# A change to a kernel

A Trainium2 kernel in raw Bass. Each change is traced through the code before it is run; then its result is given, and at the end why.

## The inputs

From the reference program:

~~~python
kernel_name = 'mk_conv_attn_hybrid_d2_conv_nchw384_r2_b14d8f'
~~~

The reference program's inputs, by name, type and shape:

~~~text
x: float32 [4, 192, 32, 32]
L0_conv_x_proj_weight: float32 [4, 38, 192]
L0_conv_dt_projs_weight: float32 [4, 192, 6]
L0_conv_dt_projs_bias: float32 [4, 192]
L0_conv_A_logs: float32 [768, 16]
L0_conv_Ds: float32 [768]
L0_conv_ln_weight: float32 [192]
L0_conv_ln_bias: float32 [192]
L1_attn_qkv_w: float32 [576, 192]
L1_attn_qkv_b: float32 [576]
L1_attn_proj_w: float32 [192, 192]
L1_attn_proj_b: float32 [192]
L1_attn_bias_table: float32 [19, 12]
L1_ffn_gate_w: float32 [192, 4]
L1_ffn_gate_b: float32 [4]
L1_ffn_w1: float32 [4, 192, 768]
L1_ffn_b1: float32 [4, 768]
L1_ffn_w2: float32 [4, 768, 192]
L1_ffn_b2: float32 [4, 192]
~~~

## The kernel

This version passes the check below. Parts that the changes do not touch are left out, as marked.

~~~python
from contextlib import ExitStack
import concourse.bass as bass
from concourse import mybir
F32 = mybir.dt.float32
BF16 = mybir.dt.bfloat16
ALU = mybir.AluOpType
ACT = mybir.ActivationFunctionType
AX = mybir.AxisListType
NB = 4
D = 192
HC = 96
HH = WW = 32
L = HH * WW
CH = 512
K = 4
# ... lines 16 to 18 left out
DD = 8
# ... lines 20 to 22 left out
TILES = HC // DD
UNITS = 2 * K
# ... lines 25 to 27 left out
EXPERTS = 4
HID = 768
# ... lines 30 to 35 stand in the diff
def head_rows(s, b, qk, part, hg):
    lo = D * qk + 4 * DH * hg
# ... lines 38 to 40 left out
        self.eng, self.sem, self.n = eng, sem, 0
# ... lines 42 to 47 left out
def prepare(nc, w, s):
    with ExitStack() as ctx:
        def sb(name, shape, dt=F32):
            return ctx.enter_context(nc.sbuf_tensor(name, shape, dt))
        sems = []
        def sem(name):
            sems.append(nc.alloc_semaphore(name))
            return sems[-1]
# ... lines 56 to 62 left out
        mean = sb("mean", [HC, 2 * NB])
# ... lines 64 to 75 left out
        with nc.Block() as block:
# ... lines 77 to 84 left out
            def _(act):
# ... lines 86 to 103 left out
                for q in range(NB, 2 * NB):
                    nc.scalar.activation(s.X[:, q // 2, q % 2, :], s.X[:, q // 2, q % 2, :], ACT.Identity,
                                         bias=shift[:, q:q + 1], scale=rstd[:, q:q + 1])
# ... lines 107 to 110 left out
            def _(pool):
                pool.memset(s.eps5[:], 1e-5).then_inc(gp, 1)
                own = 1
                def step(ins):
# ... lines 115 to 229 left out
def scan(nc, w, s):
    with ExitStack() as ctx:
        def sb(name, shape, dt=F32):
            return ctx.enter_context(nc.sbuf_tensor(name, shape, dt))
        def sem(name):
            return ctx.enter_context(nc.semaphore(name))
        HR, DR, UR, RR = 8, 4, 4, 4
# ... lines 237 to 248 left out
        decay = sb("decay", [128, DR, L])
# ... lines 250 to 253 left out
        psU = ctx.enter_context(nc.psum_tensor("psU", [128, UR, CH], F32))
        psY = ctx.enter_context(nc.psum_tensor("psY", [128, 2, CH], F32))
        psP = ctx.enter_context(nc.psum_tensor("psP", [128, 2, CH], F32))
# ... lines 257 to 263 left out
        scan_done = sem("scan_done")
# ... lines 265 to 267 left out
        z_proj, z_taken = sem("z_proj"), sem("z_taken")
# ... lines 269 to 271 left out
        row_proj, row_taken = sem("row_proj"), sem("row_taken")
        hi_ready, rest_ready = sem("hi_ready"), sem("rest_ready")
        mid_ready, lo_ready = sem("mid_ready"), sem("lo_ready")
        xt_half = sem("xt_half")
        dtu_begun, turn_seen = sem("dtu_begun"), sem("turn_seen")
# ... lines 277 to 282 stand in the diff
            return p, f, r, p + 2 * r
        def source(nb, p):
# ... lines 285 to 287 left out
        def unit_ahead(b, ui):
            return ((b + 1) % NB,) if ui == UNITS - 1 else (b,), (ui + 1) % UNITS
# ... lines 290 to 293 left out
        def made(t):
            return POOL_TILES.index(t) + 1
        def rep_slot(ui, j):
            return (3 * ui + j) % RR
        def rep_count(b, ui, j):
            return b * (16 * 3 * UNITS // RR) + (16 * ((3 * ui + j) // RR) + 16)
        def decay_of(t, r):
            if t in POOL_TILES:
                banks = psU[:, 2 * t % UR:2 * t % UR + 2, :]
                return banks[:, ::-1, :] if r else banks
# ... lines 304 to 309 stand in the diff
                pe.sem_inc(scan_done, S0)
                pe.sem_inc(summed, 2 + START)
                for first in (y_taken, hc_ready):
                    pe.sem_inc(first, START)
# ... lines 314 to 317 left out
                def z_side(q, b, ui):
# ... lines 319 to 323 left out
                    if q == 0:
                        pe.wait_ge(row_taken, b * 4 + (2 if ui < 3 else 4 if ui < 7 else 6))
                        if p:
                            pe.wait_ge(xt_half, b * 2 + 2)
                    project(psP[0:HC, c, :], s.w_dt[:, k, h, HC * f:HC * f + HC], source(nb, p)(h, CH * c), h, z_proj)
                def row_side(q, b, ui, n):
# ... lines 330 to 333 left out
                    if q == 8:
                        pe.wait_ge(z_taken, n * 2 + 4)
                        if p:
                            pe.wait_ge(xt_half, b * 2 + 2)
                    project(psP[0:4 * N, c, :], s.w_bc[:, p, h, :], source(nb, p)(h, CH * c), h, row_proj)
                def sum_states(n, ui, pair, r, trip, c, first=None):
                    if c == 0:
                        if trip == 0 and r == 0:
                            pe.wait_ge(y_taken, pair + (1 + START))
                        pe.wait_ge(hc_ready, n * TILES + (TILES + 3 * trip + 3 + START))
# ... lines 344 to 350 left out
                for c in range(2):
                    for h in range(2):
                        project(psP[0:4 * N, c, :], s.w_bc[:, 0, h, :], source(0, 0)(h, CH * c), h, row_proj)
                pe.wait_ge(row_taken, 2)
                for c in range(2):
                    for h in range(2):
                        project(psP[0:HC, c, :], s.w_dt[:, 0, h, 0:HC], source(0, 0)(h, CH * c), h, z_proj)
                pe.wait_ge(z_taken, 2)
                for c in range(2):
                    sum_states(-1, UNITS - 1, -1, 1, 1, c, first=1)
                with pe.Fori(0, NB, 1) as b:
                    for ui in range(UNITS):
                        n = b * UNITS + ui
                        pair = b * (UNITS // 2) + ui // 2
# ... lines 365 to 367 left out
                        for t in range(TILES):
                            nq = t // NBLK
                            for c in range(2):
                                q = 2 * t + c
                                g = n * (2 * TILES) + q
                                pos = c if r == 0 else 1 - c
                                if t not in POOL_TILES:
                                    pe.wait_ge(scan_done, g + (S0 - UR + 1))
                                    pe.matmul(psU[:, q % UR, :], s.b_sel[:, r, nq, :],
# ... lines 377 to 380 left out
                                if t % 3 == 1:
                                    if t >= 7:
                                        sum_states(n, ui, pair, r, t // 3 - 2, c)
                                    elif r:
# ... lines 385 to 393 stand in the diff
                    p, f, r, k = order(nu)
                    if t in (1, 2):
                        c = t - 1
                        cs = slice(CH * c, CH * c + CH)
                        bias = s.cols[:, COL_DTB + 2 * k + f:COL_DTB + 2 * k + f + 1]
# ... lines 399 to 402 left out
                        nc.scalar.activation(dt[:, cs], psP[0:HC, c, :], ACT.Relu, bias=bias)
                        nc.scalar.activation(soft[:, cs], psP[0:HC, c, :], ACT.Abs, bias=bias).then_inc(z_taken, 1)
                    if t == 3:
                        act.wait_ge(z_taken, n1 * 2 + 2)
                        nc.scalar.activation(soft[:], soft[:], ACT.Exp, scale=-1.0).then_inc(exp_own, 1)
                        act.wait_ge(exp_own, n1 + 1)
                        nc.scalar.activation(soft[:], soft[:], ACT.Ln, bias=s.one[0:HC, :]).then_inc(log_ready, 1)
                def row_evict(c, m):
                    act.wait_ge(row_proj, m * 2 + (c + 1))
                    nc.scalar.copy(rows[0:4 * N, CH * c:CH * c + CH], psP[0:4 * N, c, :]).then_inc(row_taken, 1)
                def row_hi(p, m):
                    act.wait_ge(row_taken, m * 2 + 2)
# ... lines 415 to 418 left out
                def row_side(t, b, ui):
                    if ui in (2, 6):
# ... lines 421 to 426 left out
                        if t == 8:
                            last = b * UNITS if p else b * UNITS + 4
                            act.wait_ge(scan_done, last * (2 * TILES) + S0)
# ... lines 430 to 433 left out
                def read_y(n, pair, b, ui):
                    p, f, r, k = order(ui)
                    if p == 0:
                        nc.scalar.activation(s.Y[:, b, f, :], s.X[:, b, f, :], ACT.Identity,
                                             scale=s.d_sum[:, f:f + 1]).then_inc(y_begun, 1)
                    act.wait_ge(summed, n * SUB + (2 * SUB + 1 + START))
                    act.wait_ge(y_added, pair + (2 + START))
                    nc.scalar.copy(y_new, psY[0:HC, :, :].rearrange("p c l -> p (c l)")).then_inc(y_taken, 1)
                nc.scalar.preload_act_table_set("natural_log_exp_and_others")
# ... lines 443 to 449 left out
                with act.Fori(0, NB, 1) as b:
                    for ui in range(UNITS):
                        n = b * UNITS + ui
                        p, f, r, k = order(ui)
                        for t in range(TILES):
# ... lines 455 to 458 left out
                            if t in POOL_TILES:
                                act.wait_ge(scan_done, n * (2 * TILES) + (2 * t + 2 - UR + S0))
                            else:
                                act.wait_ge(scan_done, n * (2 * TILES) + (2 * t + 2 - 2 * DR + S0))
                            nc.scalar.activation(decay_of(t, r), dt_rep[:, rep_slot(ui, j), :].rearrange("p (c l) -> p c l", c=2), ACT.Exp,
                                                 scale=s.a_neg[:, col:col + 1]).then_inc(decay_ready, 1)
                            z_side(t, unit_ahead(b, ui)[1], n + 1)
                            row_side(t, b, ui)
                            if t == 7 and r == 0:
                                read_y(n - 1, b * (UNITS // 2) + ui // 2 - 1, b if ui else (b + (NB - 1)) % NB, (ui - 1) % UNITS)
                            if ui == UNITS - 1 and t in (5, 6):
                                h = t - 5
                                act.wait_ge(dtu_ready, n + 1)
# ... lines 472 to 478 stand in the diff
                pool.sem_inc(du_ready, START)
                def increment(n, b, ui, t):
# ... lines 481 to 484 left out
                    if made(t) == MADE and ui % 2 == 0:
                        pool.wait_ge(y_added, b * (UNITS // 2) + (ui // 2 + 2 + START))
                        pool.sem_inc(du_begun, 1)
                    pool.wait_ge(dtu_in[rep_slot(ui, j)], rep_count(b, ui, j))
                    pool.tensor_tensor(du[:, made(t) - 1, :], dtu_rep[:, rep_slot(ui, j), :], b_rep[:], ALU.mult
                                       ).then_inc(du_ready, 1)
                def add_y(n, pair, b, ui):
# ... lines 492 to 497 left out
                    y = s.Y[:, b, f, :]
                    if p == 0:
                        pool.tensor_tensor(y, y, y_new, ALU.add).then_inc(y_added, 1)
                    else:
                        yt = y.rearrange("p (h w) -> p w h", h=HH)
                        pool.tensor_tensor(yt, yt, y_new.rearrange("p (w h) -> p w h", w=WW), ALU.add).then_inc(y_added, 1)
                pool.memset(hs[:], 0.0).then_inc(hc_ready, TILES)
                with pool.Fori(0, NB, 1) as b:
                    for ui in range(UNITS):
                        n = b * UNITS + ui
# ... lines 508 to 510 left out
                        for t in range(TILES):
# ... lines 512 to 514 left out
                            pool.wait_ge(scan_done, n * (2 * TILES) + (2 * t + 2 + S0))
                            h = hs[:, h_slot(ui, t), :]
                            pool.tensor_tensor(h, h, c_rep[:, nq, :], ALU.mult).then_inc(hc_ready, 1)
# ... lines 518 to 550 left out
            def _(v):
# ... lines 552 to 563 left out
                v.tensor_tensor(rows[R_ROWS, :], rows[B_ROWS, :], b_stack[B_ROWS, 0, :], ALU.subtract).then_inc(rest_ready, 1)
# ... lines 565 to 568 left out
                v.tensor_tensor(dt[:], dt[:], soft[:], ALU.add).then_inc(dt_ready, 1)
                v.wait_ge(dt_ready, 1)
                v.tensor_tensor(soft[:], dt[:], s.X[:, 0, 0, :], ALU.mult).then_inc(dtu_ready, 1)
# ... lines 572 to 574 left out
                with v.Fori(0, NB, 1) as b:
                    for ui in range(UNITS):
                        n = b * UNITS + ui
                        p, f, r, k = order(ui)
                        product(n, ui, 0, b)
                        for q in range(2 * TILES):
                            t = q // 2
                            g = n * (2 * TILES) + q
                            if q + 1 < 2 * TILES and (q + 1) // 2 not in POOL_TILES:
# ... lines 584 to 589 left out
                            if q % 2 == 0:
                                v.wait_ge(decay_ready, n * TILES + (t + 1))
# ... lines 592 to 595 left out
                            if q % 2:
                                v.wait_ge(scan_done, g + S0)
                            cs = slice(CH * pos, CH * pos + CH)
                            h, da, db = hs[:, h_slot(ui, t), cs], decay_of(t, r)[:, pos, :], psU[:, q % UR, :]
# ... lines 600 to 604 left out
                                init = 0.0
                            else:
# ... lines 607 to 612 stand in the diff
                    sp.dma_start(s.dt_dram[par, i], tile[:]).then_inc(done, 16)
                def spread_rows(i, par, rep, landed, ui, j):
                    src = s.dt_dram[par, i, BLK * j:BLK * j + BLK, :].unsqueeze(1).broadcast_to([BLK, 4, L])
# ... lines 616 to 620 left out
                def load_c(ui, nq):
                    p, f, r, k = order(ui)
                    src = s.bc_dram[p, 1].rearrange("(r q n) l -> r n q l", r=2, q=4)[r, nq]
                    sp.dma_start(c_rep[:, nq, :], src.unsqueeze(0).broadcast_to([BLK, 4, L])).then_inc(c_in[nq], 16)
                def load_b(ui):
                    p, f, r, k = order(ui)
                    src = s.bc_dram[p, 0].rearrange("(r q n) l -> r n q l", r=2, q=4)[r, SUB - 1]
                    sp.dma_start(b_rep[:], src.unsqueeze(0).broadcast_to([BLK, 4, L])).then_inc(b_in, 16)
                def store_c(p):
                    sp.dma_start(s.bc_dram[p].rearrange("i n l -> (i n) l"), rows[0:4 * N, :]).then_inc(c_stored, 16)
                sp.wait_ge(row_taken, 2)
# ... lines 632 to 647 left out
                with sp.Fori(0, NB, 1) as b:
                    for ui in range(UNITS):
# ... lines 650 to 652 left out
                        def c_free(nq):
                            sp.wait_ge(hc_ready, n * TILES + (3 * nq + 3 + TILES + START))
# ... lines 655 to 705 left out
def layer_norm(nc, s, src, dst, tag, after=None):
    with ExitStack() as ctx:
        def sb(name, shape, dt=F32):
            return ctx.enter_context(nc.sbuf_tensor(tag + name, shape, dt))
        def sem(name):
            return ctx.enter_context(nc.semaphore(tag + name))
# ... lines 712 to 717 left out
        centred, normed = sem("centred"), sem("normed")
        squared, log_ready, dev_ready = sem("squared"), sem("log_ready"), sem("dev_ready")
        both_ready, sq_ready = sem("both_ready"), sem("sq_ready")
        STEPS = 2 * NB
# ... lines 722 to 799 left out
def mid(nc, w, s):
    with ExitStack() as ctx:
        def sb(name, shape, dt=F32):
            return ctx.enter_context(nc.sbuf_tensor(name, shape, dt))
        def sem(name):
            return ctx.enter_context(nc.semaphore(name))
        SLOTS, RING, VRING, NORMS = 4, 4, 2, 4
        MT = 2 * D // 128
        GROUPS = 2 * MT
        NQ = GROUPS * NB
        V_OF = ((0, 1), (2,), (3,), (4, 5), (6,), (7,))
        Z = sb("Zq", [HC, 2, 2, L])
        raw = sb("raw", [HC, 2, 2, L])
# ... lines 813 to 837 left out
        sq_ready, var_ready, log_ready, dev_ready, normed = (
            sem("sq_ready"), sem("var_ready"), sem("log_ready"), sem("dev_ready"), sem("normed"))
        gelu_done, x_added = sem("gelu_done"), sem("x_added")
# ... lines 841 to 844 left out
        own_v, corner, corner_turned, corner_own, corner_taken, corner_split, corner_in = (
# ... lines 846 to 876 stand in the diff
                def load_x(b):
                    sp.dma_start(raw[:, b % 2, :, :], w.x[b].rearrange("(f p) h w -> p f (h w)", p=HC)).then_inc(x_in[b % 2], 16)
# ... lines 879 to 883 left out
                load_x(0)
                sp.dma_start(p_rows[:], w.projw.rearrange("(m p) d -> p m d", p=HC)).then_inc(p_in, 16)
                sp.dma_start(last_row[:], w.table[18:19, :].broadcast_to([19, HEADS])).then_inc(last_in, 16)
# ... lines 887 to 889 left out
                sp.dma_start(vb[:], w.qkvb[2 * D:3 * D].rearrange("(o d) -> o d", o=1).broadcast_to([128, D])).then_inc(vb_in, 16)
                load_x(1)
# ... lines 892 to 900 stand in the diff
                    sp.dma_start(s.qk_dram[b, :, 128 * m:128 * m + 128, CH * c:CH * c + CH].rearrange("a p l -> p a l"),
                                 parts[:, i % SLOTS, :, :]).then_inc(stored[i % SLOTS], 16)
                    if i == GROUPS:
                        sp.wait_ge(pool_ready, 4)
                        for k, rows in enumerate((s.first_rows, s.last_rows)):
                            for part in range(QPART):
                                sp.dma_start(rows[19 * part:19 * part + 19, :], pick[:, k, :]).then_inc(corner_in, 16)
                    if i == GROUPS + 1:
                        sp.wait_ge(corner_split, 1)
                        for k, stack in enumerate((s.corner_q, s.corner_k)):
# ... lines 911 to 913 left out
                    at = i - (GROUPS + 2)
                    if at == 0:
                        for k in range(SLOTS):
                            sp.wait_ge(stored[k], 16 * len(range(k, GROUPS, SLOTS)))
# ... lines 918 to 920 left out
                for k in range(SLOTS):
                    sp.wait_ge(stored[k], 16 * len(range(k, NQ, SLOTS)))
# ... lines 923 to 938 stand in the diff
                def low_part(i):
# ... lines 940 to 951 stand in the diff
                pool.wait_ge(pool_ready, 2)
# ... lines 953 to 1006 stand in the diff
                        t = pe.transpose(ps_v[:, g // 2, D * (g % 2) + HC * f:D * (g % 2) + HC * f + HC],
                                         p_pad[:, f, g, :, :].rearrange("p j c -> p (j c)"), s.ident[0:HC, 0:HC])
                pe.wait_ge(qb_in, 16)
                t = pe.transpose(ps_v[:, 1, D:D + MT], q_rows[:], s.ident[0:MT, 0:MT])
                t.then_inc(p_turned, 1)
                pe.wait_ge(w_taken, 1)
                pe.wait_ge(corner, 3)
# ... lines 1014 to 1033 stand in the diff
                            pe.wait_ge(q_taken, i - RING + 1)
                        for h in range(2):
# ... lines 1036 to 1038 left out
                        for j in V_OF[x]:
                            if nv >= VRING:
                                pe.wait_ge(v_taken, nv - VRING + 1)
                            for h in range(2):
                                t = pe.matmul(ps_v[:, nv % VRING, 0:D], Z[:, b % 2, h, 128 * j:128 * j + 128],
# ... lines 1044 to 1093 stand in the diff
                    nc.scalar.activation(val[:, i % SLOTS, :], ps_w[:, i % RING, :], ACT.Identity,
                                         bias=qb[:, m:m + 1], scale=scl[:, m:m + 1]).then_inc(q_taken, 1)
                    act.wait_ge(q_taken, i + 1)
                    if i >= SLOTS:
                        act.wait_ge(stored[i % SLOTS], 16 * (i // SLOTS))
# ... lines 1099 to 1120 stand in the diff
                    v.tensor_tensor(z, z, work[:, n % NORMS, 1, :].unsqueeze(1).broadcast_to([HC, 2, CH]), ALU.mult
# ... lines 1122 to 1132 stand in the diff
                v.memset(scl[:, 2:3], 1.0).then_inc(own_v, 1)
                v.wait_ge(p_in, 16)
                v.wait_ge(pool_ready, 1)
                for f in range(2):
                    v.tensor_copy(p_pad[:, f, :, :, 0:DH].rearrange("p g j c -> p (g j) c"),
# ... lines 1138 to 1145 stand in the diff
                        t = v.tensor_copy(w_qkv[:, f, 3 * HC * g:3 * HC * g + 3 * HC], ps_w[0:HC, 2 * f + g, 0:3 * HC])
                t.then_inc(w_taken, 1)
                v.wait_ge(tab_in, 16)
                v.wait_ge(last_in, 16)
                v.tensor_copy(corners[:, 0, :, :], hankel[:].rearrange("p e h -> p h e")[:, :, ::-1]).then_inc(corner, 1)
# ... lines 1151 to 1163 stand in the diff
                own = Own(v, corner_own)
                v.wait_ge(corner_turned, 1)
# ... lines 1166 to 1170 left out
                for i in range(NQ):
                    b, x = i // GROUPS, i % GROUPS
                    for j in V_OF[x]:
                        v.wait_ge(v_proj, nv + 1)
                        v.tensor_tensor(s.V[:, b, j, :, :], ps_v[:, nv % VRING, 0:D].rearrange("p (h d) -> p h d", d=DH),
                                        vb[:].rearrange("p (h d) -> p h d", d=DH), ALU.add).then_inc(v_taken, 1)
                        nv += 1
                    v.wait_ge(hi_ready, i + 1)
                    if i >= SLOTS:
# ... lines 1180 to 1188 stand in the diff
                            if part == QPART - 1:
                                m.then_inc(corner_split, 1)
                            else:
                                own(m)
                                own.wait()
                                own(v.tensor_tensor(corners[:], corners[:], corner_parts[:, :, part, :, :], ALU.subtract))
                                own.wait()
def attention(nc, w, s):
    with ExitStack() as ctx:
        def sb(name, shape, dt=F32):
            return ctx.enter_context(nc.sbuf_tensor(name, shape, dt))
        def sem(name):
            return ctx.enter_context(nc.semaphore(name))
        KQ = DH * len(Q_PARTS)
        KM = KQ + QPART
        NHG = 3
        GH = 4
        KT = L // 128
# ... lines 1207 to 1251 left out
        def ahead(qc, kt, before):
# ... lines 1253 to 1257 left out
        with nc.Block() as block:
# ... lines 1259 to 1316 left out
            def _(pe):
# ... lines 1318 to 1374 left out
                def half_of(b, hg, qc, before):
                    half = b * (2 * NHG) + (2 * hg + qc)
# ... lines 1377 to 1382 left out
                    for kt in range(KT):
                        sl = half * KT + kt
                        if kt:
                            late = (sl - 1, hg, kt - 1, half)
                        else:
                            late = (sl - 1, before[1], KT - 1, half - 1) if before else None
# ... lines 1389 to 1413 left out
                half = NB * 2 * NHG - 1
# ... lines 1415 to 1419 left out
            def _(act):
# ... lines 1421 to 1432 left out
                def half_of(b, hg, qc, before):
                    half = b * (2 * NHG) + (2 * hg + qc)
# ... lines 1435 to 1457 left out
                half = NB * 2 * NHG - 1
# ... lines 1459 to 1462 left out
            def _(v):
# ... lines 1464 to 1486 left out
                def half_of(b, hg, qc, before):
                    half = b * (2 * NHG) + (2 * hg + qc)
# ... lines 1489 to 1547 left out
def experts(nc, w, s):
    with ExitStack() as ctx:
        def sb(name, shape, dt=F32):
            return ctx.enter_context(nc.sbuf_tensor(name, shape, dt))
        def sem(name):
            return ctx.enter_context(nc.semaphore(name))
# ... lines 1554 to 1581 left out
        with nc.Block() as block:
# ... lines 1583 to 1651 left out
            def _(act):
                act.wait_ge(own, 2)
                nc.scalar.activation(pr[:], pr[:], ACT.Exp).then_inc(exp_ready, 1)
                with act.Fori(0, NB, 1) as b:
                    for c in range(2):
                        for e in range(EXPERTS):
                            n = b * (2 * EXPERTS) + (c * EXPERTS + e)
                            act.wait_ge(b1_turned, 2)
                            for i, t in enumerate(TURN):
# ... lines 1661 to 1663 left out
                                nc.scalar.activation(hid[:, e % 2, t, :], psH[:, t, :], ACT.Gelu,
                                                     bias=b1[:, HT * e + t:HT * e + t + 1]).then_inc(h_done, 1)
            @block.vector
            def _(v):
                chain = Own(v, own)
                def step(ins):
# ... lines 1670 to 1728 left out
def program(nc, ins, out):
# ... lines 1730 to 1733 left out
    with ExitStack() as ctx:
        def sb(name, shape, dt=F32):
            return ctx.enter_context(nc.sbuf_tensor(name, shape, dt))
        s = Views()
        s.Y = sb("Y", [HC, NB, 2, L])
# ... lines 1739 to 1741 left out
        s.average = sb("average", [HC, HC])
        s.sum_sel = sb("sum_sel", [128, 128])
        s.one = sb("one", [128, 1])
        s.eps5 = sb("eps5", [128, 1])
# ... lines 1746 to 1750 left out
        with ExitStack() as c2:
            def sb2(name, shape, dt=F32):
                return c2.enter_context(nc.sbuf_tensor(name, shape, dt))
# ... lines 1754 to 1762 left out
        with ExitStack() as c2:
            def sb2(name, shape, dt=F32):
                return c2.enter_context(nc.sbuf_tensor(name, shape, dt))
# ... lines 1766 to 1776 left out
        with ExitStack() as c2:
            def sb2(name, shape, dt=F32):
                return c2.enter_context(nc.sbuf_tensor(name, shape, dt))
# ... lines 1780 to 1812 left out
~~~

## The check

Each version is built for the chip and then run in the instruction-level simulator with its race detector on. The run must end, and the outputs must be finite and agree with the reference within bounds. A version can fail by a data race, a semaphore race, a deadlock, NaN or inf, wrong values, a read of memory that it has not written, or a refusal by the build. The simulator fills memory that was never written with NaN and refuses most reads of bytes that still belong to an earlier tile. The race detector takes semaphore waits and drains, with what follows from them, as order. Queue order serves between TensorE's matmuls and transposes, except in the row-tile case below; on another engine it does not order a compute instruction's write after an earlier compute instruction's read, whatever the distance. It also counts as data races, when nothing orders them, two engines on one PSUM bank and 32-partition quadrant, reads included; two matmuls from different row tiles of one tiling mode into one bank and quadrant; and two Pool instructions in which different Q7 cores both read or both write the same 16 partitions, the cores being counted from each operand's start partition. A wait on an engine's compute instruction covers its earlier compute instructions. Most reads of SBUF or PSUM bytes last written under another tensor's name are refused, padding included.

## Change 1, to the kernel above

~~~diff
--- before.py
+++ after.py
@@ -30,6 +30,7 @@
 HT = HID // 128
 TAIL = D - 128
 START = 1
+NORMED_IN_SCAN = 3
 COL_DTB, COL_DS, COL_LNW, COL_LNB, COL_Q, COL_K, COL_PB = 0, 8, 16, 18, 20, 22, 24
 NCOL = 26
 Q_PARTS, K_PARTS = [0, 0, 1, 1, 0, 2], [0, 1, 0, 1, 2, 0]
@@ -277,6 +278,9 @@
         alone, y_added, add_begun = sem("alone"), sem("y_added"), sem("add_begun")
         y_begun = sem("y_begun")
         b_in, du_ready, du_begun = sem("b_in"), sem("du_ready"), sem("du_begun")
+        t_mean, t_centred, t_squared, t_var = sem("t_mean"), sem("t_centred"), sem("t_squared"), sem("t_var")
+        t_log, t_dev, t_normed = sem("t_log"), sem("t_dev"), sem("t_normed")
+        TAIL_STEPS = 2 * NORMED_IN_SCAN
         S0 = 2 * DR + START
         def order(ui):
             p, f, r = ui // 4, ui // 2 % 2, ui % 2
@@ -304,6 +308,10 @@
             return decay[:, t % DR, :].rearrange("p (c l) -> p c l", c=2)
         def h_slot(ui, t):
             return (TILES * ui + t) % HR
+        def tail_rows(m):
+            return s.Y[:, m // 2, :, CH * (m % 2):CH * (m % 2) + CH]
+        def tail_work(m):
+            return decay[0:HC, m % DR, :].rearrange("p (f l) -> p f l", f=2)
         with nc.Block() as block:
             @block.tensor
             def _(pe):
@@ -385,9 +393,39 @@
                                         sum_states(n - 1, ui - 1, pair, 0, t // 3 + 2, c)
                                     else:
                                         sum_states(n - 1, (ui - 1) % UNITS, pair - 1, 1, t // 3 + 2, c)
-                for trip in (2, 3):
+                def tail_mean(m):
+                    if m >= 2:
+                        pe.wait_ge(t_centred, m - 1)
+                    for f in range(2):
+                        t = pe.matmul(psP[0:HC, m % 2, :], s.average[:], tail_rows(m)[:, f, :], start=(f == 0), stop=(f == 1))
+                    t.then_inc(t_mean, 1)
+                def tail_variance(m):
+                    pe.wait_ge(t_squared, m + 1)
+                    if m >= 2:
+                        pe.wait_ge(t_log, m - 1)
+                    for f in range(2):
+                        t = pe.matmul(psU[0:HC, m % 2, :], s.average[:], tail_work(m)[:, f, :], start=(f == 0), stop=(f == 1))
+                    t.then_inc(t_var, 1)
+                def last_sums(trip):
                     for c in range(2):
                         sum_states(NB * UNITS - 1, UNITS - 1, NB * UNITS // 2 - 1, 1, trip, c)
+                pe.wait_ge(z_taken, (NB * UNITS + 1) * 2)
+                pe.wait_ge(row_taken, (2 * NB + 1) * 2)
+                pe.wait_ge(y_added, (NB - 1) * (UNITS // 2) + 1 + START)
+                tail_mean(0)
+                tail_mean(1)
+                pe.wait_ge(scan_done, NB * UNITS * 2 * TILES + S0)
+                tail_mean(2)
+                tail_variance(0)
+                last_sums(2)
+                tail_mean(3)
+                tail_variance(1)
+                last_sums(3)
+                for m in range(4, TAIL_STEPS):
+                    tail_mean(m)
+                    tail_variance(m - 2)
+                tail_variance(TAIL_STEPS - 2)
+                tail_variance(TAIL_STEPS - 1)
             @block.scalar
             def _(act):
                 def z_side(t, nu, n1):
@@ -472,7 +510,30 @@
                                 nc.scalar.copy(xt[:, h, :].rearrange("p (w h) -> p w h", w=WW),
                                                s.X[:, (b + 1) % NB, h, :].rearrange("p (h w) -> p w h", h=HH)
                                                ).then_inc(xt_half, 1)
+                def tail_square(m):
+                    act.wait_ge(t_centred, m + 1)
+                    if m >= DR:
+                        act.wait_ge(t_normed, m - DR + 1)
+                    nc.scalar.activation(tail_work(m), tail_rows(m), ACT.Square).then_inc(t_squared, 1)
+                def tail_invert(m):
+                    act.wait_ge(t_var, m + 1)
+                    d = tail_work(m)[:, 0, :]
+                    nc.scalar.activation(d, psU[0:HC, m % 2, :], ACT.Ln, bias=s.eps5[0:HC, :]).then_inc(t_log, 1)
+                    act.wait_ge(t_log, m + 1)
+                    nc.scalar.activation(d, d, ACT.Exp, scale=-0.5).then_inc(t_dev, 1)
+                tail_square(0)
+                tail_square(1)
+                tail_invert(0)
+                tail_square(2)
+                tail_invert(1)
+                tail_square(3)
                 read_y(NB * UNITS - 1, NB * UNITS // 2 - 1, NB - 1, UNITS - 1)
+                for m in range(4, TAIL_STEPS):
+                    tail_invert(m - 2)
+                    tail_square(m)
+                tail_invert(TAIL_STEPS - 2)
+                tail_invert(TAIL_STEPS - 1)
+                nc.scalar.preload_act_table_set("gelu_and_others")
             @block.gpsimd
             def _(pool):
                 pool.sem_inc(y_added, 1 + START)
@@ -607,6 +668,18 @@
                                 at = CH - 1 if r == 0 else CH
                                 init = hs[:, h_slot(ui, t), at:at + 1]
                             v.tensor_tensor_scan(h, da, db, init, ALU.mult, ALU.add).then_inc(scan_done, 1)
+                for m in range(TAIL_STEPS + 2):
+                    if m < TAIL_STEPS:
+                        v.wait_ge(t_mean, m + 1)
+                        y = tail_rows(m)
+                        v.tensor_tensor(y, y, psP[0:HC, m % 2, :].unsqueeze(1).broadcast_to([HC, 2, CH]), ALU.subtract
+                                        ).then_inc(t_centred, 1)
+                    if m >= 2:
+                        v.wait_ge(t_dev, m - 1)
+                        v.wait_ge(t_centred, m - 1)
+                        y = tail_rows(m - 2)
+                        v.tensor_tensor(y, y, tail_work(m - 2)[:, 0, :].unsqueeze(1).broadcast_to([HC, 2, CH]), ALU.mult
+                                        ).then_inc(t_normed, 1)
             @block.sync
             def _(sp):
                 def store(i, par, tile, done):
@@ -846,31 +919,20 @@
             sem("own_v"), sem("corner"), sem("corner_turned"), sem("corner_own"), sem("corner_taken"),
             sem("corner_split"), sem("corner_in"))
         stored = [sem(f"stored{i}") for i in range(SLOTS)]
-        FIRST = {(0, 0): 0, (0, 1): 1, (1, 0): 2, (1, 1): 3, (0, 2): 4, (0, 3): 5}
-        for b in range(NB - 1):
-            for kind, ahead in ((0, 2), (1, 1)):
-                for c in range(2):
-                    if b + ahead < NB:
-                        FIRST[kind, 2 * (b + ahead) + c] = len(FIRST)
+        LAST = NB - 1
+        STEPS = [(1, 0), (1, 1), (1, 2), (1, 3), (0, 2 * LAST), (0, 2 * LAST + 1)] + [(1, c) for c in range(4, 2 * NB)]
+        LAUNCH = {(1, 2): -1, (1, 3): 2, (0, 2 * LAST): 3, (0, 2 * LAST + 1): 4}
+        LAUNCH.update({(1, c): GROUPS * (c // 2 - 1) + (2 if c % 2 else -1) for c in range(4, 2 * NB)})
+        GELU_AT = GROUPS * (LAST - 2) + 4
+        MEAN, VAR, CENTRE, SCALE, SQUARE, INVERT, SUM = 3, 5, 2, 4, 3, 4, 3
         def half(t, c, ring):
             return t[:, c // 2 % ring, :, CH * (c % 2):CH * (c % 2) + CH]
         def norm_out(kind, c):
             return half(Z, c, 2) if kind else half(s.Y, c, NB)
-        def norm_steps(b, x, first, second):
-            if b == 0 and x < 2:
-                second(0, 2 + x)
-            if b + 2 < NB:
-                if x < 2:
-                    first(0, 2 * (b + 2) + x)
-                if x in (2, 3):
-                    second(0, 2 * (b + 2) + x - 2)
-            if b + 1 < NB:
-                if x in (3, 4):
-                    first(1, 2 * (b + 1) + x - 3)
-                if x in (4, 5):
-                    second(1, 2 * (b + 1) + x - 4)
-        def gelu_at(b, x):
-            return b + 1 < NB and x == (0 if b else 1)
+        def at_slot(g, lag, do):
+            for n, step in enumerate(STEPS):
+                if LAUNCH.get(step) == g - lag:
+                    do(n, *step)
         with nc.Block() as block:
             @block.sync
             def _(sp):
@@ -892,9 +954,10 @@
                 for i in range(NQ):
                     b, x = i // GROUPS, i % GROUPS
                     c, m = x // MT, x % MT
-                    if x == 5 and b + 2 < NB:
-                        sp.wait_ge(x_added, 2 * (b + 1))
-                        load_x(b + 2)
+                    if i == 1:
+                        for late in (2, 3):
+                            sp.wait_ge(x_added, 2 * (late - 1))
+                            load_x(late)
                     sp.wait_ge(lo_ready, i + 1)
                     sp.wait_ge(mid_ready, i + 1)
                     sp.wait_ge(hi_ready, i + 1)
@@ -923,16 +986,14 @@
                 sp.wait_ge(corner_in, 4 * QPART * 16)
             @block.gpsimd
             def _(pool):
-                def add_halves(kind, c):
-                    n = FIRST[kind, c]
+                def add_halves(n, kind, c):
                     if n >= NORMS:
                         pool.wait_ge(normed, n - NORMS + 1)
                     if kind:
-                        pool.wait_ge(x_added, 2 * (c // 2) + 2)
+                        pool.wait_ge(x_added, c + 1)
                     y = half(s.Y, c, NB)
                     pool.tensor_tensor(work[:, n % NORMS, 0, :], y[:, 0, :], y[:, 1, :], ALU.add).then_inc(both_ready, 1)
-                def add_squares(kind, c):
-                    n = FIRST[kind, c]
+                def add_squares(n, kind, c):
                     pool.wait_ge(squared, n + 1)
                     q = work[:, n % NORMS, :, :]
                     pool.tensor_tensor(q[:, 0, :], q[:, 0, :], q[:, 1, :], ALU.add).then_inc(sq_ready, 1)
@@ -940,12 +1001,13 @@
                     pool.wait_ge(mid_ready, i + 1)
                     pool.tensor_tensor(parts[:, i % SLOTS, 2, :], rest[:, i % SLOTS, :], parts[:, i % SLOTS, 1, :],
                                        ALU.subtract).then_inc(lo_ready, 1)
-                add_halves(0, 0)
-                add_halves(0, 1)
                 pool.memset(p_pad[:], 0.0).then_inc(pool_ready, 1)
                 pool.memset(pick[:], 0.0).then_inc(pool_ready, 1)
-                add_squares(0, 0)
-                add_squares(0, 1)
+                for c in range(2):
+                    add_halves(c, 1, c)
+                for c in range(2):
+                    add_squares(c, 1, c)
+                add_halves(2, 1, 2)
                 pool.wait_ge(corner, 2)
                 pool.affine_select(out=corners[:, 0, :, :], in_=corners[:, 0, :, :], compare_op=ALU.is_ge, fill=0.0, base=0,
                                    pattern=[[0, HEADS], [1, 19]], channel_multiplier=-1).then_inc(corner, 1)
@@ -953,54 +1015,30 @@
                 for i, base in enumerate((0, 128 - 19)):
                     pool.affine_select(out=pick[:, i, :], in_=pick[:, i, :], compare_op=ALU.not_equal, fill=1.0, base=base,
                                        pattern=[[-1, 128]], channel_multiplier=1).then_inc(pool_ready, 1)
-                add_halves(1, 0)
-                add_halves(1, 1)
-                add_squares(1, 0)
-                add_halves(0, 2)
-                add_squares(1, 1)
-                add_halves(0, 3)
-                add_squares(0, 2)
-                add_squares(0, 3)
-                for b in range(NB):
-                    for x in range(GROUPS):
-                        i = b * GROUPS + x
-                        if b + 2 < NB:
-                            if x < 2:
-                                add_halves(0, 2 * (b + 2) + x)
-                            if x in (1, 2):
-                                add_squares(0, 2 * (b + 2) + x - 1)
-                        if i:
-                            low_part(i - 1)
-                        if b + 1 < NB:
-                            if x in (4, 5):
-                                add_squares(1, 2 * (b + 1) + x - 4)
-                            if x in (3, 4):
-                                add_halves(1, 2 * (b + 1) + x - 3)
+                for i in range(NQ):
+                    at_slot(i, SUM, add_squares)
+                    at_slot(i, 0, add_halves)
+                    if i:
+                        low_part(i - 1)
                 low_part(NQ - 1)
             @block.tensor
             def _(pe):
-                def mean(kind, c):
-                    n = FIRST[kind, c]
+                def mean(n, kind, c):
                     pe.wait_ge(both_ready, n + 1)
                     if n:
                         pe.wait_ge(centred, n)
                     pe.matmul(ps_mean[:, :], s.average[:], work[:, n % NORMS, 0, :], start=True, stop=True).then_inc(mean_ready, 1)
-                def variance(kind, c):
-                    n = FIRST[kind, c]
+                def variance(n, kind, c):
                     pe.wait_ge(sq_ready, n + 1)
                     if n:
                         pe.wait_ge(log_ready, n)
                     pe.matmul(ps_var[:, :], s.average[:], work[:, n % NORMS, 0, :], start=True, stop=True).then_inc(var_ready, 1)
-                mean(0, 0)
-                mean(0, 1)
                 pe.wait_ge(w_in, 16)
                 for m in range(6):
                     for f in range(2):
                         t = pe.transpose(ps_w[0:HC, 2 * f + m // 3, HC * (m % 3):HC * (m % 3) + HC],
                                          w_rows[:, m, HC * f:HC * f + HC], s.ident[0:HC, 0:HC])
                 t.then_inc(w_turned, 1)
-                variance(0, 0)
-                variance(0, 1)
                 pe.wait_ge(padded, 1)
                 for g in range(3):
                     for f in range(2):
@@ -1014,20 +1052,20 @@
                 for h in range(HEADS):
                     t = pe.transpose(ps_w[0:19, RING - 1, 19 * h:19 * h + 19], corners[:, 0, h, :], s.ident[0:19, 0:19])
                 t.then_inc(corner_turned, 1)
-                mean(1, 0)
-                mean(1, 1)
-                variance(1, 0)
-                mean(0, 2)
-                variance(1, 1)
-                mean(0, 3)
+                for c in range(2):
+                    mean(c, 1, c)
+                for c in range(2):
+                    variance(c, 1, c)
                 pe.wait_ge(p_taken, 1)
                 nv = 0
                 for b in range(NB):
                     for x in range(GROUPS):
                         i = b * GROUPS + x
                         c, m = x // MT, x % MT
+                        at_slot(i, MEAN, mean)
+                        at_slot(i, VAR, variance)
                         if x % MT == 0:
-                            pe.wait_ge(normed, FIRST[1, 2 * b + c] + 1)
+                            pe.wait_ge(normed, STEPS.index((1, 2 * b + c)) + 1)
                         if i == RING - 1:
                             pe.wait_ge(corner_taken, 1)
                         if i >= RING:
@@ -1044,50 +1082,43 @@
                                               w_qkv[:, h, 2 * D:3 * D], start=(h == 0), stop=(h == 1))
                             t.then_inc(v_proj, 1)
                             nv += 1
-                        norm_steps(b, x, mean, variance)
             @block.scalar
             def _(act):
-                def square(kind, c):
-                    n = FIRST[kind, c]
+                def square(n, kind, c):
                     act.wait_ge(centred, n + 1)
                     nc.scalar.activation(work[:, n % NORMS, :, :], norm_out(kind, c), ACT.Square).then_inc(squared, 1)
-                def invert(kind, c):
-                    n = FIRST[kind, c]
+                def invert(n, kind, c):
                     act.wait_ge(var_ready, n + 1)
                     d = work[:, n % NORMS, 1, :]
                     nc.scalar.activation(d, ps_var[:, :], ACT.Ln, bias=s.eps5[0:HC, :]).then_inc(log_ready, 1)
                     act.wait_ge(log_ready, n + 1)
                     nc.scalar.activation(d, d, ACT.Exp, scale=-0.5).then_inc(dev_ready, 1)
                 def gelu(b):
-                    act.wait_ge(normed, FIRST[0, 2 * b + 1] + 1)
+                    if b == LAST:
+                        act.wait_ge(normed, STEPS.index((0, 2 * b + 1)) + 1)
                     for f in range(2):
                         nc.scalar.activation(s.Y[:, b, f, :], s.Y[:, b, f, :], ACT.Gelu,
                                              bias=s.cols[:, COL_LNB + f:COL_LNB + f + 1],
                                              scale=s.cols[:, COL_LNW + f:COL_LNW + f + 1]).then_inc(gelu_done, 1)
-                    nc.scalar.preload_act_table_set("natural_log_exp_and_others")
                 def middle_part(i):
                     act.wait_ge(rest_ready, i + 1)
                     nc.scalar.copy(parts[:, i % SLOTS, 1, :], rest[:, i % SLOTS, :]).then_inc(mid_ready, 1)
+                for b in range(LAST):
+                    gelu(b)
                 nc.scalar.preload_act_table_set("natural_log_exp_and_others")
-                square(0, 0)
-                square(0, 1)
-                invert(0, 0)
-                invert(0, 1)
-                gelu(0)
-                square(1, 0)
-                square(1, 1)
-                invert(1, 0)
+                square(0, 1, 0)
+                square(1, 1, 1)
                 act.wait_ge(p_turned, 1)
                 nc.scalar.copy(s.w_proj[:, 0:2, :], ps_v[:, 0, 0:2 * D].rearrange("p (g d) -> p g d", g=2))
                 nc.scalar.copy(s.w_proj[:, 2, :], ps_v[:, 1, 0:D])
                 nc.scalar.copy(qb[:], ps_v[:, 1, D:D + MT]).then_inc(p_taken, 1)
-                square(0, 2)
-                invert(1, 1)
-                square(0, 3)
+                invert(0, 1, 0)
+                invert(1, 1, 1)
                 act.wait_ge(own_v, 2)
                 for i in range(NQ):
                     b, x = i // GROUPS, i % GROUPS
                     m = x % MT
+                    at_slot(i, SQUARE, square)
                     if i >= SLOTS:
                         act.wait_ge(rest_ready, i - SLOTS + 1)
                     act.wait_ge(q_proj, i + 1)
@@ -1099,22 +1130,21 @@
                     nc.scalar.copy(parts[:, i % SLOTS, 0, :], val[:, i % SLOTS, :]).then_inc(hi_ready, 1)
                     if i:
                         middle_part(i - 1)
-                    norm_steps(b, x, square, invert)
-                    if gelu_at(b, x):
-                        gelu(b + 1)
+                    at_slot(i, INVERT, invert)
+                    if i == GELU_AT:
+                        gelu(LAST)
+                        nc.scalar.preload_act_table_set("natural_log_exp_and_others")
                 middle_part(NQ - 1)
             @block.vector
             def _(v):
-                def centre(kind, c):
-                    n = FIRST[kind, c]
+                def centre(n, kind, c):
                     v.wait_ge(mean_ready, n + 1)
                     if kind and c >= 4:
                         v.wait_ge(v_proj, 8 * (c // 2 - 1))
                         v.wait_ge(q_proj, GROUPS * (c // 2 - 1))
                     v.tensor_tensor(norm_out(kind, c), half(s.Y, c, NB), ps_mean[:, :].unsqueeze(1).broadcast_to([HC, 2, CH]),
                                     ALU.subtract).then_inc(centred, 1)
-                def scale(kind, c):
-                    n = FIRST[kind, c]
+                def scale(n, kind, c):
                     v.wait_ge(dev_ready, n + 1)
                     v.wait_ge(centred, n + 1)
                     z = norm_out(kind, c)
@@ -1122,11 +1152,10 @@
                                     ).then_inc(normed, 1)
                 def add_x(b):
                     v.wait_ge(x_in[b % 2], 16 * (b // 2 + 1))
-                    for f in range(2):
-                        v.wait_ge(gelu_done, 2 * b + f + 1)
-                        v.tensor_tensor(s.Y[:, b, f, :], raw[:, b % 2, f, :], s.Y[:, b, f, :], ALU.add).then_inc(x_added, 1)
-                centre(0, 0)
-                centre(0, 1)
+                    v.wait_ge(gelu_done, 2 * b + 2)
+                    for c in range(2):
+                        y = half(s.Y, 2 * b + c, NB)
+                        v.tensor_tensor(y, half(raw, 2 * b + c, 2), y, ALU.add).then_inc(x_added, 1)
                 v.memset(scl[:, 0:1], DH ** -0.5)
                 v.memset(scl[0:64, 1:2], DH ** -0.5)
                 v.memset(scl[64:128, 1:2], 1.0)
@@ -1138,8 +1167,9 @@
                                   p_rows[:, f, :].rearrange("p (g c) -> p g c", c=DH))
                     t = v.tensor_copy(p_pad[:, f, 0, 0, DH:DH + 1], s.cols[:, COL_PB + f:COL_PB + f + 1])
                 t.then_inc(padded, 1)
-                scale(0, 0)
-                scale(0, 1)
+                add_x(0)
+                for c in range(2):
+                    centre(c, 1, c)
                 v.wait_ge(w_turned, 1)
                 for f in range(2):
                     for g in range(2):
@@ -1151,13 +1181,9 @@
                 v.wait_ge(corner, 1)
                 v.tensor_tensor(corners[:, 0, :, :], corners[:, 0, :, :], last_row[:].unsqueeze(2).broadcast_to([19, HEADS, 19]),
                                 ALU.subtract).then_inc(corner, 1)
-                add_x(0)
-                centre(1, 0)
-                centre(1, 1)
-                scale(1, 0)
-                centre(0, 2)
-                scale(1, 1)
-                centre(0, 3)
+                for c in range(2):
+                    scale(c, 1, c)
+                add_x(1)
                 v.wait_ge(p_taken, 1)
                 v.wait_ge(own_v, 1)
                 v.tensor_tensor(qb[:], qb[:], scl[:], ALU.mult).then_inc(own_v, 1)
@@ -1180,9 +1206,12 @@
                         v.wait_ge(lo_ready, i - SLOTS + 1)
                     v.tensor_tensor(rest[:, i % SLOTS, :], val[:, i % SLOTS, :], parts[:, i % SLOTS, 0, :],
                                     ALU.subtract).then_inc(rest_ready, 1)
-                    if x and gelu_at(b, x - 1):
-                        add_x(b + 1)
-                    norm_steps(b, x, centre, scale)
+                    at_slot(i, CENTRE, centre)
+                    at_slot(i, SCALE, scale)
+                    if i == 1:
+                        add_x(2)
+                    if i == GELU_AT:
+                        add_x(LAST)
                     if i == 2:
                         for part in range(QPART):
                             m = v.tensor_copy(corner_parts[:, :, part, :, :], corners[:])
~~~

### Trace

1. Hunks in order.
- A constant `NORMED_IN_SCAN = 3`, seven `t_*` semaphores, and `TAIL_STEPS` = 6.
- `tail_rows` (half rows of `s.Y`) and `tail_work` (`decay` slots m % 4).
- PE in scan: tail means into `psP`, variances into `psU` banks 0 and 1, and `last_sums` split per trip.
- ACT in scan: squares, `Ln` and `Exp` in `decay`, then a gelu table preload. Vector in scan: centre and scale of `s.Y` in place.
- mid: `FIRST` and `norm_steps` give way to `STEPS`, `LAUNCH` and `at_slot`.
- mid sync: `load_x(2)` and `load_x(3)` move to i == 1.
- mid Pool, PE, ACT and Vector: prologues rebuilt, and launches made by slot. `x_added` now counts column halves.

2. PE tail in scan: is `psP` free? `pe.wait_ge(z_taken, (NB * UNITS + 1) * 2)` asks 66. The prologue gives 2 and 32 units give 64, total 66. `row_taken` asks (2*4+1)*2 = 18, which matches the in-loop wait `b * 4 + 6` at b = 3. Both can be met, and they follow the ACT reads of `psP`.

3. Is `s.Y` final for b 0..2 by then? The wait on `y_added` asks 3*4+1+START. Pool seeds `1 + START`, and each pair adds 1, so twelve pairs must be added, which is all of b 0..2. Those bytes are ordered before `tail_mean(0)`, and Vector follows through `t_mean`.

4. `psU` and `decay`: can a scan still be using them? Vector's first centre comes after its whole scan loop in its program, and a wait on an engine's compute instruction covers its earlier compute instructions. `tail_square(0)` waits `t_centred` 1, and `tail_variance(0)` waits `t_squared` 1. Bank reuse: `tail_variance(2)` waits `t_log` 1, and `tail_mean(2)` waits `t_centred` 1. Slot reuse: `tail_square(4)` waits `t_normed` 1, and `t_var` was waited by the earlier invert. The Trainium skill's PSUM page forbids two engines on one bank and quadrant together; here the two always hold different banks or are ordered by these waits.

5. Does the scan tail hang?
- PE goes mean 0, 1, all scans, mean 2, variance 0, `last_sums(2)`, mean 3, variance 1, `last_sums(3)`.
- Do the last scans need `last_sums`? Slots repeat every 8 tiles, so tiles 8 to 11 of the last unit need tiles 0 to 3 summed. Those are trips 0 and 1, issued in the loop at t == 7 and t == 10. So no.
- ACT goes square 0, 1, invert 0, square 2, invert 1, square 3, `read_y`. Square 2 needs centre 2, which needs mean 2, available early. Centre 3 comes after scale 0, which needs `t_dev` 1 from invert 0, already issued.
- Then variance(4) and variance(5) get squares 4 and 5 in order, and `t_log` 3 and 4 come from inverts 2 and 3. It runs out.
- The writer of `s.average` is in left-out lines.

6. mid tables. MT = 3, GROUPS = 6, NQ = 24, `GELU_AT` = 10. `STEPS` indices: (1,0)..(1,3) are 0..3, (0,6) and (0,7) are 4 and 5, (1,4)..(1,7) are 6..9. Launch slots for 2..9: -1, 2, 3, 4, 5, 8, 11, 14, in step order, so the semaphore counts keep their order.

7. Prologue of mid, where blocks were removed. The old PE code began with `mean(0, 0)` and `mean(0, 1)` before `pe.wait_ge(w_in, 16)`. Those are gone. Which PE instruction is now the first to increment `mean_ready`? Only `mean` does so. PE's list now reads:
- wait `w_in`, transposes of `w_rows`, inc `w_turned`;
- wait `padded`, transposes, wait `qb_in`, inc `p_turned`;
- `pe.wait_ge(w_taken, 1)`;
- `pe.wait_ge(corner, 3)`, corner transposes, inc `corner_turned`;
- `mean(0, 1, 0)`, `mean(1, 1, 1)`, then the variances.

So `mean_ready` stays 0 until `w_taken` reaches 1 and `corner` reaches 3.

8. Vector's list in the same block: memsets of `scl`, wait `p_in`, wait `pool_ready` 1, copies into `p_pad`, inc `padded`. Then `add_x(0)`: `x_in[0]` 16 and `gelu_done` 2, both reachable, since ACT starts with `gelu(0)` and no wait for b < LAST. It leaves `x_added` = 2. Next comes `centre(0, 1, 0)`, whose first line is `v.wait_ge(mean_ready, n + 1)` with n = 0, so it asks 1. Only after both centres stand `v.wait_ge(w_turned, 1)`, the copies into `w_qkv`, and `t.then_inc(w_taken, 1)`.

Can anything else raise `w_taken`? The only printed increment is that one. Could a left-out line lie between? The stretches around `w_taken` on both engines are printed without a gap. Before the change the centres at this place were fed by means issued at the head of the PE list.

So PE waits for `w_taken` 1, which Vector gives after `centre(0)`. Vector waits for `mean_ready` 1, which PE gives after that `w_taken` wait. Neither can move.

9. Does the `corner` wait close a second cycle? Pool runs `add_halves(0, 1, 0)` (`x_added` 1, met) and `add_halves(1, 1, 1)` (2, met). It then stops in `add_squares(0, 1, 0)` at `pool.wait_ge(squared, n + 1)`. ACT's `square(0, 1, 0)` waits `centred` 1, from the stuck centre. Pool's affine select on `corners` comes after, and so does the `add_halves(2, 1, 2)` that needs `x_added` 3, given only by `add_x(1)` after the scales. PE's `corner` 3 needs that affine select, so PE would still be blocked if `w_taken` were met. Two independent rings meet in the same prologue.

10. Remaining places, briefly. `load_x(2)` waits `x_added` 2 and `load_x(3)` waits 4, given by `add_x(0)` and `add_x(1)`, so the `raw` slots are free. In the loop Vector's `centre` of step 2 stands in slot 1 and PE's mean opens slot 2, with no wait between on PE that needs it. `add_halves` with `c + 1` matches the new column order of `add_x`. None of this is reached.

11. Weighing. The scan tail holds on the printed lines. In mid, PE at `pe.wait_ge(w_taken, 1)` and Vector at `v.wait_ge(mean_ready, n + 1)` hold each other up on every schedule, since each engine's own list fixes the order. No race seen on the printed lines comes before it. The forecast is a deadlock at the start of mid.

Verdict before the run: it deadlocks (chance of passing: 3 in 100).

### Result

The version deadlocked.

~~~text
DeadlockException: Deadlock detected!
simulate(): machine quiescent with 24 timeline(s) still parked — deadlock:
  core 0 I-5594: parked on SemWait { wait: SyncWait { sync_type: semaphore, id: 186, ant_name: Some("qlo"), wait_mode: sem_ge_imm, wait_value: Some(1), wait_reg: None }, receive_overhead_ns: 0 }
  core 0 I-5760: parked on SemWait { wait: SyncWait { sync_type: semaphore, id: 165, ant_name: Some("squared"), wait_mode: sem_ge_imm, wait_value: Some(1), wait_reg: None }, receive_overhead_ns: 35 }
  core 0 I-5881: parked on SemWait { wait: SyncWait { sync_type: semaphore, id: 175, ant_name: Some("w_taken"), wait_mode: sem_ge_imm, wait_value: Some(1), wait_reg: None }, receive_overhead_ns: 12 }
  core 0 I-6134: parked on SemWait { wait: SyncWait { sync_type: semaphore, id: 164, ant_name: Some("centred"), wait_mode: sem_ge_imm, wait_value: Some(1), wait_reg: None }, receive_overhead_ns: 8 }
[cut]
~~~

## Trying a fix

Steps 8 and 9 found it: PE is parked on `w_taken` 1, ACT on `centred` 1 and Pool on `squared` 1, all behind Vector's unfed first centre. The message is cut before Vector. Moving means and variances above the `w_taken` wait opens both rings.

~~~diff
--- before.py
+++ after.py
@@ -1048,4 +1048,8 @@
                 t = pe.transpose(ps_v[:, 1, D:D + MT], q_rows[:], s.ident[0:MT, 0:MT])
                 t.then_inc(p_turned, 1)
+                for c in range(2):
+                    mean(c, 1, c)
+                for c in range(2):
+                    variance(c, 1, c)
                 pe.wait_ge(w_taken, 1)
                 pe.wait_ge(corner, 3)
@@ -1053,8 +1057,4 @@
                     t = pe.transpose(ps_w[0:19, RING - 1, 19 * h:19 * h + 19], corners[:, 0, h, :], s.ident[0:19, 0:19])
                 t.then_inc(corner_turned, 1)
-                for c in range(2):
-                    mean(c, 1, c)
-                for c in range(2):
-                    variance(c, 1, c)
                 pe.wait_ge(p_taken, 1)
                 nv = 0
~~~

After `p_turned`, the means feed both centres, squares and sums; ACT can invert, so `variance(1, 1, 1)` gets `log_ready` 1. Vector then reaches the scales and `add_x(1)`, giving Pool `x_added` 3 before its corner select. Counts and `ps_mean`, `ps_var` reuse stay unchanged. The loop launches trace through on the printed waits, step 2 included. The remaining risk is a left-out wait or a race that the deadlock hid, which weighs less. Chance of passing: 85 in 100.

The patched version passed the check.

The run confirms the order on TensorE's queue in the simulator; the patched version was not run on a chip. The patch cures the fault and keeps the change's launches. The first means still stand behind `w_in`, `padded` and `qb_in`, as in the change, and the corner transposes now stand behind both variances. The means and the variances were moved together, so the run proves neither move alone. By the code, moving the means alone would leave a ring: the variances would stand behind `corner` 3, which needs Pool past `add_halves(2, 1, 2)`, and so `add_x(1)` after the scales, which need the variances.

## Why change 1 failed

The rule comes from the code: a wait cannot be met by an instruction behind it on a queue that it blocks. Before the change `mean(0, 0)` and `mean(0, 1)` headed TensorE's list, ahead of every wait on Vector's copies, and Vector's `centre(1, 0)` stood behind its `w_taken` copies. The change put the kind-1 centres before those copies but left their means behind TensorE's `w_taken` wait. A chip would hang too, since the Trainium skill's page on debugging hangs lists an unsatisfiable set of semaphore waits as a cause; not run.

The trace in hindsight. The forecast was right, by the right cause; steps 7 and 8 decided it.

Step 10 is false in "None of this is reached": `add_halves` for columns 0 and 1 has its `c + 1` waits of 1 and 2 met by `add_x(0)` and runs in the prologue, as step 9 itself counts.

Step 3 miscounts. `read_y` for pair 0 asks `y_added` 2 + START, one more than the seed, so the add for the leading pair -1 is counted too, and twelve adds reach only pair 10. Pair 11, the last of b = 2, is ordered by another path: `sum_states` for pair 15 waits for `y_taken` 17, which follows ACT's read of pair 14, and that read waits for `y_added` 17, which covers pair 13.

Step 8 is wrong about the old place of the centres: `centre(0, 0)` and `centre(0, 1)` stood near the head of Vector's list, and `scale(0, 0)` and `scale(0, 1)` stood where the new centres stand.

The second ring of step 9, through `corner` 3, is real in the code, and the patched version has neither ring.

The patched version, unchanged in the scan, settles the scan tail in the simulator, including the writer of `s.average` that step 5 left to unseen lines.

To carry over. When work is dropped from an engine's prologue and other work takes over its place on a second engine, list in order the queues that their waits link (here Pool's and ACT's too, for the second ring) and check that the first producer of each semaphore (here `mean_ready`) stands before any wait that the consumer's later instructions must meet.
